# A change to a kernel

A Trainium2 kernel in raw Bass. Each change is traced through the code before it is run; then its result is given, and at the end why.

## The inputs

From the reference program:

~~~python
kernel_name = 'mk_gnn_preln_d2_gnn_r64_57b8d2'
~~~

The reference program's inputs, by name, type and shape:

~~~text
x: float32 [100000, 64]
src: int32 [25000]
dst: int32 [25000]
edge_attr_32: float32 [25000, 32]
L0_gnn_W_conv: float32 [64, 64]
L0_gnn_b_conv: float32 [64]
L0_gnn_W_res: float32 [64, 64]
L0_gnn_b_res: float32 [64]
L0_gnn_gamma: float32 [64]
L0_gnn_beta: float32 [64]
L1_gnn_W_m1: float32 [160, 80]
L1_gnn_b_m1: float32 [80]
L1_gnn_W_m2: float32 [80, 64]
L1_gnn_b_m2: float32 [64]
L1_gnn_W_c1: float32 [128, 96]
L1_gnn_b_c1: float32 [96]
L1_gnn_W_c2: float32 [96, 64]
L1_gnn_b_c2: float32 [64]
~~~

## The kernel

This version passes the check below. Parts that the changes do not touch are left out, as marked.

~~~python
from contextlib import ExitStack
import concourse.bass as bass
from concourse import mybir
F32 = mybir.dt.float32
BF16 = mybir.dt.bfloat16
I32 = mybir.dt.int32
ALU = mybir.AluOpType
ACT = mybir.ActivationFunctionType
AX = mybir.AxisListType.X
P = 128
D = 64
DE = 32
EJ = 4
EW = EJ * D
ER = 2 * EJ
EC = ER * D
EG = P * EJ
R = 16
RD = R * D
K = RD // P
STEP = P * R
# ... lines 22 to 29 left out
CUBIC0 = 20.35420036315918
SQUEEZE = 237.76480398581353
# ... lines 32 to 38 stand in the diff
PUTS_AHEAD = 18
LEAD = 3
# ... lines 41 to 46 stand in the diff
    def after(self, step, k=None):
        return step * self.incs + (self.incs if k is None else k)
    def part(self, eng, step, k):
        if step >= 0:
            eng.wait_ge(self.sem, step * self.incs + k)
    def done(self, eng, step):
        self.part(eng, step, self.incs)
class Slots:
    def __init__(self, sems, incs=16, before=0):
        self.sems, self.incs, self.before = sems, incs, before
    def of(self, step):
        return self.sems[(self.before + step) % len(self.sems)]
    def after(self, step):
        return ((self.before + step) // len(self.sems) + 1) * self.incs
    def done(self, eng, step):
        if step >= 0:
            eng.wait_ge(self.of(step), self.after(step))
    def all_done(self, eng, steps):
# ... lines 65 to 71 stand in the diff
    PT = (N - NS * STEP) // R
    NG = E // EG
    assert PT * R + NS * STEP == N and PT <= P and NG == NS and PT * EJ + NG * EG == E
    assert N < 1 << 20 and NS % 2 == 0
    S = NS + 1
    G = NG + 1
    PAIRS = NS // 2 + 1
    H1, H2 = 80, 96
    with ExitStack() as ctx:
        def sb(name, shape, dt=F32):
            return ctx.enter_context(nc.sbuf_tensor(name, shape, dt))
# ... lines 83 to 86 left out
        def stage(name, incs=1):
            return Stage(sem(name), incs)
        def slots(name, n, incs=16):
            return Slots([sem(f"{name}{q}") for q in range(n)], incs)
# ... lines 91 to 94 left out
        edge_agg = nc.dram_tensor("edge_agg", (G, P, EW), F32).ap()
        prev_row = nc.dram_tensor("prev_row", (E,), F32).ap()
        next_row = nc.dram_tensor("next_row", (E,), F32).ap()
        ident = sb("ident", [P, P])
# ... lines 99 to 109 left out
        wres2, wc1_node, wc1, wm2 = at["wres2"], at["wc1_node"], at["wc1"], at["wm2"][0:H1, :]
        wconv = at["wconv"][0:D + 1, :]
        wc2 = at["wc2"][0:H2 + 1, :]
        wm1, wm1_edge = at["wm1"], at["wm1_edge"]
        bres2, bm1, bm2, bc1, bc2 = at["bres2"], at["bm1"][0:H1, :], at["bm2"], at["bc1"][0:H2, :], at["bc2"]
# ... lines 115 to 123 left out
        xt = [sb(f"xt{q}", [P, RD]) for q in range(XS)]
        xc = [sb(f"xc{q}", [P, RD]) for q in range(CS)]
        sq = [sb(f"sq{q}", [P, RD]) for q in range(2)]
        hT = sb("hT", [P, RD])
        rT = [sb(f"rT{q}", [P, RD]) for q in range(2)]
        part = [sb(f"part{q}", [P, RD]) for q in range(4)]
# ... lines 130 to 135 stand in the diff
        rsum = sb("rsum", [P, 2 * S])
        rsq = sb("rsq", [P, S])
        stat = sb("stat", [P, 5, 2 * R + 2 * ER])
        flat = gout[1]
# ... lines 140 to 143 left out
        spare = cT[0][:, :, :].rearrange("p a n -> p (a n)")
        bias_rest = spare[0:D + 1, 0:2 * D].rearrange("p (i d) -> p i d", i=2)
        bias_part = spare[0:D + 1, 2 * D:5 * D].bitcast(BF16)[:, 0:3 * D].rearrange("p (i d) -> p i d", i=3)
# ... lines 147 to 159 stand in the diff
        mask = [same[0], same[1]] + [t_[:, q * EG:(q + 1) * EG] for t_ in (rb[0], rb[1], xc[0]) for q in range(2)]
        fillT = sums
        fill_b = sb("fill_b", [D + 1, 2 * D])
        attr = sb("attr", [P, EG])
        m1T, m2T = heT, xe[0:2]
# ... lines 165 to 172 stand in the diff
        gram_sum = sb("gram_sum", [P, 1])
        bnw = heT[0][:, :].rearrange("p (i d) -> p i d", d=D)
        W = [pb(f"banks{i}") for i in range(4)]
        def bank(i):
            return W[i // 2][:, (i % 2) * HALF:(i % 2 + 1) * HALF]
        bank_sum = bank(3)
# ... lines 179 to 186 left out
        s_b = sem("vector_bias_parts")
        s_put = sem("put_indices_ready")
        s_zero = sem("agg_rows_zeroed")
        s_bnd = sem("bn_vector")
# ... lines 191 to 205 left out
        X_st = slots("gathered_rows_stashed", GS)
        E_sm = slots("same_next_loaded", 2)
        E_ctr = stage("edge_centered", 2)
# ... lines 209 to 221 left out
        E_st = slots("edge_r_stored", 6)
        E_f = stage("agg_ready", 3)
        E_stat = stage("edge_stats_added")
        G_p = slots("agg_scattered", 4, 16 * EJ)
        G_a = slots("edge_agg_gathered", RS, 16 * EJ)
        Y_st = Slots(X_st.sems, before=G)
# ... lines 228 to 256 stand in the diff
        C_sq = stage("edge_x2_squared")
        C_ss = stage("edge_x2_squares_summed")
# ... lines 259 to 262 left out
        C_m1 = stage("message1_product")
# ... lines 264 to 268 left out
        C_cg = stage("edge_c_gelu")
        C_o = stage("pair_out_product")
# ... lines 271 to 277 stand in the diff
                return a[s * STEP:(s + 1) * STEP, :].rearrange("(p r) d -> p (r d)", r=R)
            return a[main:N, :].rearrange("(p r) d -> p (r d)", r=R)
        def nodes_of(s):
            return P if s < NS else PT
        def edges_of(g):
            return P if g < NG else PT
# ... lines 284 to 287 left out
        def is_step(s):
            return 0 <= s < S
        def is_group(g):
            return 0 <= g < G
        ROUNDS = LEAD + PAIRS + 2
        def node_pair(t_):
            if t_ < 0 or t_ in EDGES_ONLY:
                return [None, None]
            i = t_ - sum(1 for e in EDGES_ONLY if e < t_)
            return [s if is_step(s) else None for s in (2 * i, 2 * i + 1)]
        def edge_pair(t_):
            return 2 * (t_ - LEAD), 2 * (t_ - LEAD) + 1
        def gathered_by(us):
            n = (us - 12.0) / 11.8
# ... lines 302 to 309 stand in the diff
            return a.rearrange("p (r d) -> p r d", d=D)
        def side(a, k):
            return a.rearrange("p (j s d) -> p j s d", s=2, d=D)[:, :, k, :]
# ... lines 313 to 322 left out
        def _(sp):
            def load_x(s):
                A_ctr.done(sp, s - XS)
                p = nodes_of(s)
                sp.dma_start(xt[s % XS][0:p, :], dense_rows(x, s)).then_inc(A_x.of(s), 16)
# ... lines 328 to 357 left out
            def zero_rows(s):
                p = nodes_of(s)
                sp.dma_start(dense_rows(agg_rows, s), zero[0:p, :]).then_inc(s_zero, 16)
            stashed = 0
# ... lines 362 to 364 left out
            for t_ in range(ROUNDS):
# ... lines 366 to 368 left out
                stashed = stash_to(gathered_by(now))
# ... lines 370 to 380 left out
                if t_ >= LEAD:
                    stashed = stash_to(gathered_by(now + 9.0))
# ... lines 383 to 385 left out
                if t_ >= LEAD:
                    stashed = stash_to(gathered_by(now + 18.0))
            def load_rows(s):
                if s < XS:
                    sp.wait_ge(A_ctr.sem, A_ctr.after(S - 1))
# ... lines 391 to 399 stand in the diff
                    A_st.all_done(sp, S)
                elif s == 2:
                    sp.wait_ge(E_t.sem, E_t.after(G - 1))
                    sp.wait_ge(E_w.sem, E_w.after(G - 1))
                B_rb.done(sp, s - RB)
                p = nodes_of(s)
                sp.dma_start(blocks(rt[s % RB][:, :], p), blocks(r_rows[s], p)).then_inc(B_r.of(s), 16)
# ... lines 407 to 413 stand in the diff
                    E_st.all_done(sp, G)
# ... lines 415 to 422 stand in the diff
            def load_prev(g):
                C_ms.done(sp, g - MS)
# ... lines 425 to 433 stand in the diff
                    p = edges_of(g)
                    sp.wait_ge(G_a.of(g), G_a.after(g))
                    sp.dma_start(edge_agg[g][0:p, :], agg_ring[g % RS][0:p, :]).then_inc(Y_st.of(g), 16)
            stashed = 0
            for s in range(4):
                load_rows(s)
            for s in range(2):
# ... lines 441 to 467 stand in the diff
                a = 2 * i
# ... lines 469 to 479 stand in the diff
            C_put.all_done(sp, G)
        @block.gpsimd
        def _(pool):
            A = nc.gpsimd
            A.memset(ident[:, :], 0.0).then_inc(s_c, 1)
# ... lines 485 to 509 left out
            def put_agg(n):
                g = group_of(n)
                p = edges_of(g)
                G_p.done(pool, n - 4)
                pool.wait_ge(E_f.sem, E_f.after(n))
                waits_end()
                for j in range(EJ):
# ... lines 517 to 541 stand in the diff
                pool.wait_ge(C_fin.sem, C_fin.after(g))
                waits_end()
                for j in range(EJ):
                    scatter(out, idx_of(put_last, g, j, p), agg_of(g, p)[:, j * D:(j + 1) * D], C_put.of(g))
            for n in range(G):
# ... lines 547 to 549 left out
                if n == FIRST_PUT:
                    pool.wait_ge(s_put, 2)
                    pool.wait_ge(s_zero, 16 * S)
                if n > FIRST_PUT and (n - FIRST_PUT) % 3 == 0:
# ... lines 554 to 576 stand in the diff
                if g == last:
                    B_st.all_done(pool, S)
                due = min(g - 9, 2 * (g - last))
                while put < due:
# ... lines 581 to 586 left out
        def _(dve):
# ... lines 588 to 599 left out
            def in_stage(st, step):
                k = [0]
                def done(ins):
                    k[0] += 1
                    ins.then_inc(st.sem, 1)
                    st.part(dve, step, k[0])
# ... lines 606 to 611 left out
            def setup_weights():
                dve.wait_ge(s_w, 16)
                V.tensor_copy(bias_part[:, 0, :], bias_in).then_inc(s_b, 1)
                dve.wait_ge(s_b, 1)
                for i in range(2):
                    V.tensor_tensor(bias_rest[:, i, :], bias_rest[:, 0, :] if i else bias_in, bias_part[:, i, :],
                                    ALU.subtract).then_inc(s_b, 1)
                    dve.wait_ge(s_b, 2 + 2 * i)
                    V.tensor_copy(bias_part[:, i + 1, :], bias_rest[:, i, :]).then_inc(s_b, 1)
                    dve.wait_ge(s_b, 3 + 2 * i)
# ... lines 622 to 628 stand in the diff
                for k in range(2):
                    V.tensor_tensor(flat[0:FP, (3 + k) * FC:(4 + k) * FC], flat[0:FP, k * FC:(k + 1) * FC].bitcast(I32),
# ... lines 631 to 636 left out
                V.tensor_scalar(first[:, :], same_prev, -1.0, 1.0, ALU.mult, ALU.add).then_inc(s_v, 1)
                V.scalar_tensor_tensor(out=put_first[:, :], in0=same_prev, scalar=float(BEYOND), in1=dst_idx,
                                       op0=ALU.mult, op1=ALU.add).then_inc(s_put, 1)
                V.scalar_tensor_tensor(out=put_last[:, :], in0=same_next, scalar=float(BEYOND), in1=dst_idx,
                                       op0=ALU.mult, op1=ALU.add).then_inc(s_put, 1)
# ... lines 642 to 644 left out
            def sum_squares(total, squares, squared, step, st):
                squared.done(dve, step)
                V.tensor_reduce(total, rows(squares), AX, ALU.add).then_inc(st.sem, 1)
# ... lines 648 to 651 left out
            def subtract_mean(tile, source, total, st, step, k):
                V.tensor_reduce(total, rows(source), AX, ALU.add).then_inc(st.sem, 1)
                st.part(dve, step, k)
                V.scalar_tensor_tensor(out=rows(tile), in0=per_row(total), scalar=-1.0 / D, in1=rows(source),
                                       op0=ALU.mult, op1=ALU.add).then_inc(st.sem, 1)
            def relu_scale(tile, source, deviation, st):
                V.scalar_tensor_tensor(out=tile, in0=source, scalar=0.0, in1=per_row(deviation), op0=ALU.max,
                                       op1=ALU.mult).then_inc(st.sem, 1)
            def dstat(i, s, p):
                return stat[0:p, i, (s % 2) * R:(s % 2 + 1) * R]
# ... lines 662 to 676 left out
            def edge_score(n):
                p = edges_of(group_of(n))
                t_ = ec[n % 4][0:p, :]
# ... lines 680 to 758 left out
            def link(ins):
                c[0] += 1
                ins.then_inc(s_bnd, 1)
                dve.wait_ge(s_bnd, c[0])
            dve.wait_ge(A_relu.sem, A_relu.after(S - 1))
            dve.wait_ge(A_rsq.sem, A_rsq.after(S - 1))
# ... lines 765 to 791 left out
            def setup_fill():
# ... lines 793 to 796 left out
                dve.wait_ge(s_fill, 1)
# ... lines 798 to 848 stand in the diff
                dve.wait_ge(C_ft.sem, C_ft.after(g))
                dve.wait_ge(C_sm.of(g), C_sm.after(g))
                C_as.done(dve, g - 2)
                C_fs.done(dve, g - 1)
                carry = fillT[1 - g % 2][0:D, EG - 1:EG] if g else 0.0
                V.tensor_tensor_scan(fillT[g % 2][0:D, 0:c_], mask[g % MS][0:D, 0:c_], bank(0)[0:D, 0:c_], carry,
                                     ALU.mult, ALU.add).then_inc(C_fs.sem, 1)
# ... lines 856 to 861 left out
            def edge_h2(g):
                p = edges_of(g)
                t_ = ec[g % 4][0:p, :]
# ... lines 865 to 867 left out
                here = rows(agg_of(g, p))
                V.tensor_tensor(here, here, side(t_, 0), ALU.add).then_inc(C_h.sem, 1)
            def message_scan(g):
                c_ = edges_of(g) * EJ
                dve.wait_ge(C_g2.sem, C_g2.after(g))
                dve.wait_ge(C_sm.of(g), C_sm.after(g))
# ... lines 874 to 876 left out
                V.tensor_tensor_scan(pairT[g % 4][D:P, 0:c_], mask[g % MS][D:P, 0:c_], m2T[g % 2][D:P, 0:c_], carry,
                                     ALU.mult, ALU.add).then_inc(C_ms.sem, 1)
            def edge_final(g):
                p = edges_of(g)
                here = rows(agg_of(g, p))
# ... lines 882 to 889 left out
            for i in range(PAIRS + 3):
                a, b = 2 * i, 2 * i + 1
                pair = [g for g in (a, b) if is_group(g)]
# ... lines 893 to 920 left out
        def _(act):
            A = nc.scalar
            act.wait_ge(s_w, 16)
            def square(s, ready, summed, st):
                p = nodes_of(s)
                ready.done(act, s)
                summed.done(act, s - 2)
                A.activation(sq[s % 2][0:p, :], xc[s % CS][0:p, :], ACT.Square).then_inc(st.sem, 1)
# ... lines 929 to 1023 left out
                    copy_heT(b)
                    edge_exp(b)
# ... lines 1026 to 1088 stand in the diff
                act.wait_ge(C_t.sem, C_t.after(g))
                C_c.done(act, g - 4)
                C_ms.done(act, g - 3)
                if g == 0:
                    act.wait_ge(B_ss.sem, B_ss.after(S - 1))
                A.activation(pairT[g % 4][:, 0:c], bank(3)[:, 0:c], ACT.Copy).then_inc(C_tc.sem, 1)
            def copy_dst_x2(g):
# ... lines 1096 to 1106 stand in the diff
                C_ms.done(act, g - 2)
                if g == 0:
                    B_st.all_done(act, S)
                A.activation(m2T[g % 2][D:P, 0:c], bank(0)[D:P, 0:c], ACT.Gelu, bias=bm2[D:P, :])\
                 .then_inc(C_g2.sem, 1)
            def edge_gelu_c(g):
# ... lines 1113 to 1115 left out
                if g == 0:
                    act.wait_ge(B_rb.sem, B_rb.after(S - 1))
# ... lines 1118 to 1125 left out
            for i in range(PAIRS + 3):
# ... lines 1127 to 1131 left out
                    edge_gelu_c(u)
                if is_group(p):
                    edge_gelu1(p)
                if is_group(q):
                    copy_edge(q)
                if is_group(a):
                    edge_square(a, edges_of(a), C_f, C_ss, C_sq)
                    copy_dst_x2(a)
                if is_group(v):
                    edge_gelu_c(v)
# ... lines 1142 to 1154 left out
        def _(pe):
            T = nc.tensor
# ... lines 1157 to 1159 left out
            def transpose_h(s, b, to, st):
                p = nodes_of(s)
                for i in range(4):
                    c = (4 * b + i) * P
                    ins = T.transpose(to[:, c:c + p], xc[s % CS][0:p, c:c + P], ident[0:p, 0:p])
                ins.then_inc(st.sem, 1)
# ... lines 1166 to 1177 left out
            def transpose_weighted(n):
# ... lines 1179 to 1181 left out
                for j in range(EJ):
                    ins = T.transpose(bank(4 + n % 2)[0:D + 1, j * p:(j + 1) * p], weighted[n % 2][0:p, j, :],
                                      ident[0:p, 0:p])
                ins.then_inc(E_wt.sem, 1)
            def conv_product(n):
# ... lines 1187 to 1189 left out
                for j in range(EJ):
                    ins = T.matmul(bank(2 + 5 * (n % 2))[0:p, j * (D + 1):(j + 1) * (D + 1)], sums[n % 2][:, j * p:(j + 1) * p],
                                   wconv[:, :], start=(j == 0), stop=(j == EJ - 1))
                ins.then_inc(E_acc.sem, 1)
            def transpose_edges(n):
# ... lines 1195 to 1197 left out
                for j in range(EJ):
                    ins = T.transpose(bank(6)[:, j * P:j * P + p], ec[n % 4][0:p, j * P:(j + 1) * P], ident[0:p, 0:p])
                ins.then_inc(E_t.sem, 1)
            def edge_r_product(n):
# ... lines 1202 to 1208 left out
                T.matmul(bank(6)[0:p, :], ones16[:, 0:p], b_res, start=False, stop=True).then_inc(E_r.sem, 1)
            def edge_stats(n):
# ... lines 1211 to 1214 left out
                here, r_dst = agg_of(g, p), side(rr[n % 6][0:p, :], 0)
                T.matmul(bank_sum[:, 0:EW], ones[0:p, :], here, start=(n == 0), stop=False)
                for k in range(2):
                    two = here[:, k * P:(k + 1) * P]
                    T.matmul(bank_sum[:, EW:EW + P], two, r_dst[:, 2 * k:2 * k + 2, :], start=False, stop=False)
                    ins = T.matmul(bank_sum[:, EW + P:EW + 2 * P], two, two, start=False,
                                   stop=(n == G - 1 and k == 1))
                ins.then_inc(E_stat.sem, 1)
# ... lines 1223 to 1241 left out
                        conv_product(n - 2)
            pe.wait_ge(s_bnd, BN_PARTS)
# ... lines 1244 to 1264 stand in the diff
                if b:
                    pe.wait_ge(B_cg.sem, B_cg.after(s, 1))
# ... lines 1267 to 1294 stand in the diff
                if is_step(q):
                    transpose_h2(q, 0)
# ... lines 1297 to 1315 stand in the diff
            def sum_edges(g):
                p = edges_of(g)
                to = bank(1 + g % 2)[0:p, :]
                C_f.done(pe, g - 2)
                C_xd.done(pe, g - 2)
                if g == 0:
                    pe.wait_ge(B_ht.sem, B_ht.after(S - 1))
                    pe.wait_ge(s_fill, 6)
                pe.wait_ge(C_x.of(g), C_x.after(g))
                T.matmul(to, ident[0:p, 0:p], rr[g % 6][0:p, :], start=True, stop=False)
                pe.wait_ge(C_fs.sem, C_fs.after(g))
                for j in range(EJ):
                    ins = T.matmul(to[:, j * P:(j + 1) * P], fillT[g % 2][0:D + 1, j * p:(j + 1) * p], fill_b[:, :],
                                   start=False, stop=(j == EJ - 1))
                ins.then_inc(C_as.sem, 1)
            def transpose_pair(g):
# ... lines 1332 to 1334 left out
                if g == 0:
                    pe.wait_ge(B_ht.sem, B_ht.after(S - 1))
                for j in range(EJ):
                    ins = T.transpose(bank(3)[:, j * p:(j + 1) * p], ec[g % 4][0:p, j * P:(j + 1) * P], ident[0:p, 0:p])
                ins.then_inc(C_t.sem, 1)
            def message1(g):
                c = edges_of(g) * EJ
                k = (g % 4) * DE
                pe.wait_ge(C_ea.of(g), C_ea.after(g))
                C_g1.done(pe, g - 1)
                if g == 0:
                    pe.wait_ge(B_cg.sem, B_cg.after(S - 1))
                T.matmul(bank(5)[0:H1, 0:c], wm1_edge[k:k + DE, :], attr[k:k + DE, 0:c], start=True, stop=False)
                pe.wait_ge(C_tc.sem, C_tc.after(g))
                T.matmul(bank(5)[0:H1, 0:c], wm1[:, :], pairT[g % 4][:, 0:c], start=False, stop=True)\
                 .then_inc(C_m1.sem, 1)
# ... lines 1351 to 1362 left out
            def pair_out(k):
# ... lines 1364 to 1366 left out
                for g in range(2 * k, min(2 * k + 2, G)):
# ... lines 1368 to 1370 left out
                    ins = T.matmul(bank(6)[h:h + D, 0:c], wc2[0:H2, :], ecT[g % 2][0:H2, 0:c], start=True, stop=True)
                ins.then_inc(C_o.sem, 1)
            def pair_back(k):
# ... lines 1374 to 1379 left out
                for j in range(EJ):
                    ins = T.transpose(bank(7)[0:p, j * P:j * P + w], outT[k % 2][0:w, j * p:(j + 1) * p], ident[0:w, 0:w])
# ... lines 1382 to 1421 left out
BN_DONE = 29
# ... lines 1423 to 1451 left out
    return np.concatenate([out[name] for name, _ in PACKED], axis=1)
def edge_layout(src, dst):
    import numpy as np
    E = len(src)
    G = -(-E // EG)
# ... lines 1457 to 1460 left out
    idx = np.zeros((P, 4, G, EJ), np.int32)
    main = (G - 1) * EG
    idx[:, :, :G - 1] = four[:, :main].reshape(4, G - 1, EJ, P).transpose(3, 0, 1, 2)
    rest = four[:, main:E].reshape(4, EJ, -1)
# ... lines 1465 to 1470 stand in the diff
def kernel(**inputs):
    import numpy as np
    import concourse.bacc as bacc
# ... lines 1474 to 1479 stand in the diff
    for name, a in laid.items():
        a = np.ascontiguousarray(a)
# ... lines 1482 to 1487 left out
~~~

## The check

Each version is built for the chip and then run in the instruction-level simulator with its race detector on. The run must end, and the outputs must be finite and agree with the reference within bounds. A version can fail by a data race, a semaphore race, a deadlock, NaN or inf, wrong values, a read of memory that it has not written, or a refusal by the build. The simulator fills memory that was never written with NaN and refuses most reads of bytes that still belong to an earlier tile.

## Change 1, to the kernel above

~~~diff
--- before.py
+++ after.py
@@ -32,7 +32,8 @@
 NEWTON = 8
 XS = 6
 CS = 3
-RS = 4
+RS = 8
+HS = 5
 GS = 8
 XB = 8
 RB = 4
@@ -41,6 +42,7 @@
 FIRST_PUT = 30
 EDGES_ONLY = (9, 16, 23)
 MS = 8
+MI = 4
 class Stage:
     def __init__(self, sem, incs=1):
         self.sem, self.incs = sem, incs
@@ -65,7 +67,7 @@
         for s in range(max(0, steps - len(self.sems)), steps):
             self.done(eng, s)
 def program(nc, t, out):
-    x, eaT = t["x"], t["edge_attr_t"]
+    x, xT, eaT = t["x"], t["x_t"], t["edge_attr_t"]
     N = x.shape[0]
     E = eaT.shape[1]
     NS = N // STEP
@@ -130,6 +132,7 @@
         xb = xt + part[0:2]
         rt = rT + part[2:4]
         rb = [sb(f"rb{q}", [P, RD]) for q in range(2)]
+        cen = sb("cen", [P, P])
         cT = [sb(f"cT{b}", [H2 + 1, 2, HALF]) for b in range(2)]
         gout = [sb(f"gout{q}", [P, RD]) for q in range(2)]
         r_junk, zero = rb[0], rb[1]
@@ -147,13 +150,16 @@
         agg = sb("agg", [P, G * EW])
         xe = [part[q // 2][:, (q % 2) * EC:(q % 2 + 1) * EC] for q in range(4)]
         ec = [part[2 + q // 2][:, (q % 2) * EC:(q % 2 + 1) * EC] for q in range(4)]
-        esq = [sb(f"esq{q}", [P, EC]) for q in range(2)]
+        esq_pair = sb("esq_pair", [P, 2 * EC])
+        esq = [esq_pair[:, q * EC:(q + 1) * EC] for q in range(2)]
         rr = [sb(f"rr{q}", [P, EC]) for q in range(6)]
         prod = sb("prod", [P, EW])
         score = [sb(f"score{q}", [P, EJ]) for q in range(2)]
         weighted = [sb(f"weighted{q}", [P, EJ, D + 1]) for q in range(2)]
         sums = [sb(f"sums{q}", [D + 1, EG]) for q in range(2)]
-        heT = [sb(f"heT{q}", [P, EG]) for q in range(2)]
+        heT_pair = sb("heT_pair", [P, 2 * EG])
+        heT = [heT_pair[:, q * EG:(q + 1) * EG] for q in range(2)]
+        hx = [esq_pair, xc[0], xc[1], xc[2], heT_pair]
         inv = [sb(f"inv{q}", [P, EJ]) for q in range(2)]
         gram = sb("gram", [P, 2, P])
         same = [sb(f"same{q}", [P, EG]) for q in range(2)]
@@ -165,8 +171,11 @@
         ecT = [rT[0][:, q * EG:(q + 1) * EG] for q in range(2)]
         outT = [rT[1][:, q * EG:(q + 1) * EG] for q in range(2)]
         pairT = [sq[q // 2][:, (q % 2) * EG:(q % 2 + 1) * EG] for q in range(4)]
-        x_ring = [sb(f"x_ring{q}", [P, EC]) for q in range(2)] + [gout[0][:, 0:EC], gout[0][:, EC:2 * EC]] + xe
-        agg_ring = [sb(f"agg_ring{q}", [P, EW]) for q in range(RS)]
+        x_own = [sb(f"x_ring{q}", [P, EC]) for q in range(2)]
+        x_ring = x_own + [gout[0][:, 0:EC], gout[0][:, EC:2 * EC]] + xe
+        agg_in = [sb(f"agg_in{q}", [P, EW]) for q in range(MI)]
+        agg_ring = [sb(f"agg_ring{q}", [P, EW]) for q in range(RS // 2)] + \
+                   [t_[:, k * EW:(k + 1) * EW] for t_ in x_own for k in range(2)]
         bncol = sb("bncol", [P, 2])
         bnz = sb("bnz", [P, 2, D])
         bne = sb("bne", [P, D])
@@ -228,29 +237,29 @@
         B_x = Slots(A_x.sems, before=S)
         B_r = slots("r_loaded", RB)
         B_rb = stage("r_normed")
-        B_rt = stage("r_transposed")
-        B_f = stage("x2_centered", 3)
+        B_f = stage("x2_made")
+        B_cen = stage("x2_centered")
         B_sq = stage("x2_squared")
         B_ss = stage("x2_squares_summed")
         B_inv = stage("x2_deviations_inverted", NEWTON + 1)
         B_h = stage("h2_ready")
-        B_y = stage("h2_added_to_x2")
         B_t = stage("h2_transposed", 2)
         B_ht = stage("h2T_copied", 2)
         B_c = stage("c_product", 2)
         B_cg = stage("c_gelu", 2)
         B_o = stage("out_product", 2)
         B_og = stage("out_gelu", 2)
+        B_bk = stage("x2_and_out_rows_summed")
         B_fin = stage("final_row_ready")
         B_st = slots("final_rows_stored", XB)
         C_ld = Slots(E_st.sems, before=G)
-        C_ga = slots("gathered_agg_added", 4)
+        C_ga = slots("gathered_agg_loaded", MI)
         C_x = slots("edge_x_added", 4)
         C_ea = slots("edge_attr_loaded", 4)
         C_sm = slots("same_prev_loaded", MS)
         C_ft = stage("agg_transposed")
         C_fs = stage("agg_filled")
-        C_ra = stage("edge_r_scaled")
+        C_ra = stage("edge_r_scaled", 2)
         C_as = stage("edge_x2_summed")
         C_xd = stage("dst_x2_copied")
         C_f = stage("edge_x2_centered", 2)
@@ -271,7 +280,7 @@
         C_og = stage("pair_out_gelu")
         C_bt = stage("pair_out_transposed")
         C_fin = stage("dst_final_ready")
-        C_put = slots("final_rows_scattered", 4, 16 * EJ)
+        C_put = Slots(G_p.sems, 16 * EJ, before=G)
         main = NS * STEP
         def dense_rows(a, s):
             if s < NS:
@@ -302,8 +311,8 @@
             return max(0, min(G, int(n if n < FIRST_PUT else FIRST_PUT + 0.87 * (n - FIRST_PUT))))
         def round_start(t_):
             return 11.6 * min(t_, LEAD) + 24.6 * max(t_ - LEAD, 0)
-        def agg_groups(s):
-            return PUTS_AHEAD + s + 1 + (s + 1) // 6
+        def agg_gathered(i):
+            return max(0, min(G, 3 * i - 30))
         def blocks(a, p):
             return a if p == P else a.rearrange("f (k n) -> f k n", n=P)[:, :, 0:p]
         def rows(a):
@@ -391,9 +400,8 @@
                 elif s == XS:
                     sp.wait_ge(E_ctr.sem, E_ctr.after(G - 1))
                     X_st.all_done(sp, G)
-                B_st.done(sp, s - XB)
-                p = nodes_of(s)
-                sp.dma_start(xb[s % XB][0:p, :], dense_rows(x, s)).then_inc(B_x.of(s), 16)
+                B_bk.done(sp, s - XB)
+                sp.dma_start(xb[s % XB][:, :], xT[s]).then_inc(B_x.of(s), 16)
             def load_r(s):
                 if s == 0:
                     sp.wait_ge(A_rsq.sem, A_rsq.after(S - 1))
@@ -407,7 +415,7 @@
             def store_final(s):
                 sp.wait_ge(B_fin.sem, B_fin.after(s))
                 p = nodes_of(s)
-                sp.dma_start(dense_rows(out, s), xb[s % XB][0:p, :]).then_inc(B_st.of(s), 16)
+                sp.dma_start(dense_rows(out, s), hx[s % HS][0:p, :]).then_inc(B_st.of(s), 16)
             def load_edges(g):
                 C_as.done(sp, g - 6)
                 if g < 6:
@@ -415,8 +423,12 @@
                     sp.wait_ge(E_stat.sem, E_stat.after(G - 1))
                 p = edges_of(g)
                 sp.dma_start(rr[g % 6][0:p, :], edge_r[g][0:p, :]).then_inc(C_ld.of(g), 16)
+            def load_agg(g):
+                C_ra.part(sp, g - MI, 1)
+                p = edges_of(g)
+                sp.wait_ge(Y_st.of(g), Y_st.after(g))
+                sp.dma_start(agg_in[g % MI][0:p, :], edge_agg[g][0:p, :]).then_inc(C_ga.of(g), 16)
             def load_attr(g):
-                C_m1.done(sp, g - 4)
                 c = edges_of(g) * EJ
                 q = (g % 4) * DE
                 sp.dma_start(attr[q:q + DE, 0:c], eaT[:, g * EG:g * EG + c]).then_inc(C_ea.of(g), 16)
@@ -425,9 +437,9 @@
                 if g < 2:
                     sp.wait_ge(E_scan.sem, E_scan.after(G - 1))
                 elif g < MS:
-                    sp.wait_ge(B_rt.sem, B_rt.after(S - 1))
-                    sp.wait_ge(B_t.sem, B_t.after(S - 1))
-                    sp.wait_ge(B_y.sem, B_y.after(S - 1))
+                    B_f.done(sp, S - 1)
+                    if g >= MS - 2:
+                        B_st.all_done(sp, S)
                 load_same(mask[g % MS], prev_row, g, g, 0, P, C_sm)
             def stash_agg(g0, g1):
                 for g in range(g0, g1):
@@ -441,27 +453,28 @@
                 load_r(s)
             for s in range(4, XB):
                 load_rows(s)
-            for s in range(2, RB):
+            for s in range(2, RB + 2):
                 load_r(s)
             for i in range(PAIRS + 2):
                 a = 2 * i
-                for s in (a + RB, a + RB + 1):
+                for s in (a + RB + 2, a + RB + 3):
                     if is_step(s):
                         load_r(s)
+                for s in (a + 4, a + 5):
+                    if s >= XB and is_step(s):
+                        load_rows(s)
                 if i == PAIRS - 1:
                     for g in range(2):
                         load_prev(g)
                     for g in range(6):
                         if g < 4:
                             load_attr(g)
+                            load_agg(g)
                         load_edges(g)
-                for s in (a - 3, a - 2):
+                for s in (a - 4, a - 3):
                     if is_step(s):
                         store_final(s)
-                for s in (a - 5 + XB, a - 4 + XB):
-                    if s >= XB and is_step(s):
-                        load_rows(s)
-                due = min(G, max(stashed, agg_groups(min(a - 2, S - 1)) - G))
+                due = max(stashed, agg_gathered(i))
                 stash_agg(stashed, due)
                 stashed = due
             for i in range(PAIRS + 1):
@@ -469,11 +482,11 @@
                 if i == 0:
                     for g in range(2, 4):
                         load_prev(g)
-                for g, do in ((a + 6, load_edges), (a + 7, load_edges), (a + 4, load_prev), (a + 5, load_prev),
-                              (a + 4, load_attr), (a + 5, load_attr)):
+                for g, do in ((a + 4, load_agg), (a + 6, load_edges), (a + 5, load_agg), (a + 7, load_edges),
+                              (a + 4, load_prev), (a + 5, load_prev)):
                     if is_group(g):
                         do(g)
-                due = max(stashed, min(G, agg_groups(S - 1) - G + a + 3))
+                due = max(stashed, min(G, agg_gathered(PAIRS + 1) + a + 2))
                 stash_agg(stashed, due)
                 stashed = due
             B_st.all_done(sp, S)
@@ -517,25 +530,16 @@
                     scatter(agg_rows, idx_of(put_first, g, j, p), agg_of(g, p)[:, j * D:(j + 1) * D], G_p.of(n))
             def gather_agg(g):
                 p = edges_of(g)
+                if g == RS // 2:
+                    X_st.all_done(pool, G)
                 Y_st.done(pool, g - RS)
                 waits_end()
                 for j in range(EJ):
                     gather(agg_ring[g % RS][0:p, j * D:(j + 1) * D], agg_rows, idx_of(src_idx, g, j, p), G_a.of(g))
-            def add_agg(g):
-                p = edges_of(g)
-                pool.wait_ge(C_ld.of(g), C_ld.after(g))
-                pool.wait_ge(Y_st.of(g), Y_st.after(g))
-                A.dma_start(side(rr[g % 6][0:p, :], 1), rows(edge_agg[g][0:p, :]), accum_op=ALU.add)\
-                 .then_inc(C_ga.of(g), 16)
             def add_x(g):
                 p = edges_of(g)
                 C_ra.done(pool, g)
                 A.dma_start(rr[g % 6][0:p, :], edge_x[g][0:p, :], accum_op=ALU.add).then_inc(C_x.of(g), 16)
-            def add_h2(s):
-                p = nodes_of(s)
-                pool.wait_ge(B_h.sem, B_h.after(s))
-                here = xb[s % XB][0:p, :]
-                A.tensor_tensor(here, here, xc[s % CS][0:p, :], ALU.add).then_inc(B_y.sem, 1)
             def put_final(g):
                 p = edges_of(g)
                 C_put.done(pool, g - 4)
@@ -554,23 +558,16 @@
                     put_agg((n - FIRST_PUT) // 3 - 1)
             for n in range((G - 1 - FIRST_PUT) // 3, PUTS_AHEAD):
                 put_agg(n)
-            for s in range(S):
-                add_h2(s)
-                for n in range(agg_groups(s - 1), agg_groups(s)):
-                    if is_group(n):
-                        put_agg(n)
-                    if n == G:
-                        G_p.all_done(pool, G)
-                    if is_group(n - G):
-                        gather_agg(n - G)
-            ahead = agg_groups(S - 1) - G
+            for n in range(PUTS_AHEAD, G):
+                put_agg(n)
+            G_p.all_done(pool, G)
+            ahead = G - 6
             last = G - ahead
+            E_ctr.done(pool, G - 1)
+            for g in range(ahead):
+                gather_agg(g)
             put = 0
-            for g in range(2):
-                add_agg(g)
             for g in range(G):
-                if is_group(g + 2):
-                    add_agg(g + 2)
                 add_x(g)
                 if is_group(g + ahead):
                     gather_agg(g + ahead)
@@ -622,7 +619,13 @@
                 for i in range(3):
                     V.tensor_copy(bias16[32 * i:32 * i + 1, :, :],
                                   cols(bias_part[32 * i:32 * i + 1, i, :], K)).then_inc(s_b, 1)
+                V.memset(cen[:, :], 0.0).then_inc(s_b, 1)
+                dve.wait_ge(s_b, 9)
+                for q in range(2):
+                    V.memset(cen[q * D:q * D + D, q * D:q * D + D], -1.0 / D).then_inc(s_b, 1)
+                dve.wait_ge(s_b, 11)
                 dve.wait_ge(s_c, 2)
+                V.tensor_tensor(cen[:, :], cen[:, :], ident[:, :], ALU.add).then_inc(s_b, 1)
                 V.tensor_tensor(fold[:, :], ident[:, 0:D], ident[:, D:P], ALU.add).then_inc(s_b, 1)
             def setup_same():
                 dve.wait_ge(s_flat, 16)
@@ -798,51 +801,49 @@
                 V.tensor_tensor(fill_b[0:D, 0:D], ident[0:D, 0:D], bn[0:D, 0, :], ALU.mult).then_inc(s_fill, 1)
                 for k in range(2):
                     V.tensor_copy(fill_b[D:D + 1, k * D:(k + 1) * D], bn[D:D + 1, 1, :]).then_inc(s_fill, 1)
-            def x2_center(s):
-                p = nodes_of(s)
-                here = xb[s % XB][0:p, :]
+            def make_x2(s):
+                p = nodes_of(s)
+                here = blocks(xb[s % XB][:, :], p)
                 dve.wait_ge(B_x.of(s), B_x.after(s))
-                dve.wait_ge(B_rt.sem, B_rt.after(s))
-                V.tensor_tensor(here, W[0][0:p, :], here, ALU.add).then_inc(B_f.sem, 1)
-                dve.wait_ge(B_f.sem, B_f.after(s, 1))
-                B_t.done(dve, s - CS)
-                B_y.done(dve, s - CS)
-                B_sq.done(dve, s - 2)
-                subtract_mean(xc[s % CS][0:p, :], here, dstat(0, s, p), B_f, s, 2)
+                dve.wait_ge(B_rb.sem, B_rb.after(s))
+                V.tensor_tensor(here, here, blocks(rb[s % 2][:, :], p), ALU.add).then_inc(B_f.sem, 1)
+            def scale_h2(s):
+                p = nodes_of(s)
+                B_st.done(dve, s - HS)
+                relu_scale(rows(hx[s % HS][0:p, :]), rows(W[s % 2][0:p, :]), dstat(3, s, p), B_h)
             def final_rows(s):
                 p = nodes_of(s)
-                here = xb[s % XB][0:p, :]
-                dve.wait_ge(B_og.sem, B_og.after(s))
-                dve.wait_ge(B_y.sem, B_y.after(s))
-                V.tensor_tensor(here, here, gout[s % 2][0:p, :], ALU.add).then_inc(B_fin.sem, 1)
+                here = hx[s % HS][0:p, :]
+                dve.wait_ge(B_bk.sem, B_bk.after(s))
+                V.tensor_tensor(here, W[s % 2][0:p, :], here, ALU.add).then_inc(B_fin.sem, 1)
+            X_st.all_done(dve, G)
+            make_x2(0)
+            make_x2(1)
             for i in range(PAIRS + 2):
                 a, b = 2 * i, 2 * i + 1
                 pair = [s for s in (a, b) if is_step(s)]
-                if a in pair:
-                    x2_center(a)
-                if is_step(a - 3):
-                    final_rows(a - 3)
-                if b in pair:
-                    x2_center(b)
-                if a in pair:
-                    p = nodes_of(a)
-                    sum_squares(dstat(1, a, p), sq[0][0:p, :], B_sq, a, B_ss)
-                if b in pair:
-                    sum_squares(dstat(1, b, P), sq[1][:, :], B_sq, b, B_ss)
-                if is_step(a - 2):
-                    final_rows(a - 2)
+                for s in (a, b):
+                    if is_step(s - 4):
+                        final_rows(s - 4)
+                    if is_step(s + 2):
+                        make_x2(s + 2)
+                for s in pair:
+                    p = nodes_of(s)
+                    sum_squares(dstat(1, s, p), sq[s % 2][0:p, :], B_sq, s, B_ss)
                 if pair:
                     invert(i, nodes_of(pair[-1]), 0, R * len(pair), B_inv, B_ss, pair[-1])
                 for s in pair:
-                    p = nodes_of(s)
-                    t_ = rows(xc[s % CS][0:p, :])
-                    relu_scale(t_, t_, dstat(3, s, p), B_h)
+                    scale_h2(s)
                 if i == 1:
                     setup_fill()
             def scale_r(g):
                 p = edges_of(g)
                 here = rows(rr[g % 6][0:p, :])
+                to = side(rr[g % 6][0:p, :], 1)
+                dve.wait_ge(C_ld.of(g), C_ld.after(g))
                 dve.wait_ge(C_ga.of(g), C_ga.after(g))
+                V.tensor_tensor(to, to, rows(agg_in[g % MI][0:p, :]), ALU.add).then_inc(C_ra.sem, 1)
+                dve.wait_ge(C_ra.sem, C_ra.after(g, 1))
                 V.tensor_tensor(here, here, cols(bn[0:p, 0, :], ER), ALU.mult).then_inc(C_ra.sem, 1)
             def fill_scan(g):
                 c_ = edges_of(g) * EJ
@@ -1026,63 +1027,70 @@
             def norm_r(s):
                 p = nodes_of(s)
                 act.wait_ge(B_r.of(s), B_r.after(s))
-                B_rt.done(act, s - 2)
+                B_f.done(act, s - 2)
                 if s < 2:
                     act.wait_ge(A_rsq.sem, A_rsq.after(S - 1))
                     act.wait_ge(s_zero, 16 * S)
                 A.activation(blocks(rb[s % 2][:, :], p), blocks(rt[s % RB][:, :], p), ACT.Identity,
                              bias=bn2[:, 1:2], scale=bn2[:, 0:1]).then_inc(B_rb.sem, 1)
+            def square_x2(s):
+                p = nodes_of(s)
+                act.wait_ge(B_cen.sem, B_cen.after(s))
+                B_ss.done(act, s - 2)
+                A.activation(sq[s % 2][0:p, :], W[s % 2][0:p, :], ACT.Square).then_inc(B_sq.sem, 1)
             def gelu_c(s, b):
                 p = nodes_of(s)
                 act.wait_ge(B_c.sem, B_c.after(s, b + 1))
                 B_o.part(act, s - 1, b + 1)
-                A.activation(blocks(cT[b][0:H2, 0, :], p), blocks(bank(4)[0:H2, :], p), ACT.Gelu, bias=bc1[:, :])
-                A.activation(blocks(cT[b][0:H2, 1, :], p), blocks(bank(5)[0:H2, :], p), ACT.Gelu, bias=bc1[:, :])\
+                A.activation(blocks(cT[b][0:H2, 0, :], p), blocks(bank(5)[0:H2, :], p), ACT.Gelu, bias=bc1[:, :])
+                A.activation(blocks(cT[b][0:H2, 1, :], p), blocks(bank(6)[0:H2, :], p), ACT.Gelu, bias=bc1[:, :])\
                  .then_inc(B_cg.sem, 1)
             def gelu_out(s, b):
                 p = nodes_of(s)
                 c = slice(b * HALF, (b + 1) * HALF)
                 act.wait_ge(B_o.sem, B_o.after(s, b + 1))
-                B_fin.done(act, s - 2)
-                A.activation(gout[s % 2][0:p, c], bank(6 + b)[0:p, :], ACT.Gelu).then_inc(B_og.sem, 1)
+                B_bk.done(act, s - 2)
+                A.activation(blocks(gout[s % 2][:, c], p), blocks(bank(7), p), ACT.Gelu, bias=bc2[:, :])\
+                 .then_inc(B_og.sem, 1)
             def copy_h2T(s, b):
                 p = nodes_of(s)
                 c = slice(b * HALF, (b + 1) * HALF)
                 act.wait_ge(B_t.sem, B_t.after(s, b + 1))
                 B_c.part(act, s - 1, b + 1)
-                A.activation(blocks(hT[:, c], p), blocks(W[1][:, c], p), ACT.Copy).then_inc(B_ht.sem, 1)
+                A.activation(blocks(hT[:, c], p), blocks(bank(4), p), ACT.Copy).then_inc(B_ht.sem, 1)
             act.wait_ge(s_bnd, BN_DONE)
-            norm_r(0)
-            norm_r(1)
+            for s in range(4):
+                norm_r(s)
             for i in range(PAIRS + 1):
                 a, b = 2 * i, 2 * i + 1
                 p, q = a - 2, a - 1
                 if is_step(p):
                     copy_h2T(p, 0)
-                    copy_h2T(p, 1)
                     gelu_c(p, 0)
                 if is_step(a):
-                    square(a, B_f, B_ss, B_sq)
+                    square_x2(a)
+                if is_step(p):
+                    copy_h2T(p, 1)
+                if is_step(b):
+                    square_x2(b)
                 if is_step(p):
                     gelu_c(p, 1)
-                if is_step(a + 2):
-                    norm_r(a + 2)
+                if is_step(a + 4):
+                    norm_r(a + 4)
                 if is_step(p):
                     gelu_out(p, 0)
                 if is_step(q):
                     copy_h2T(q, 0)
-                if is_step(b):
-                    square(b, B_f, B_ss, B_sq)
                 if is_step(p):
                     gelu_out(p, 1)
                 if is_step(q):
+                    gelu_c(q, 0)
                     copy_h2T(q, 1)
-                    gelu_c(q, 0)
-                    gelu_c(q, 1)
-                if is_step(b + 2):
-                    norm_r(b + 2)
+                if is_step(b + 4):
+                    norm_r(b + 4)
                 if is_step(q):
                     gelu_out(q, 0)
+                    gelu_c(q, 1)
                     gelu_out(q, 1)
             def copy_edge(g):
                 c = edges_of(g) * EJ
@@ -1096,11 +1104,18 @@
                 p = edges_of(g)
                 act.wait_ge(C_f.sem, C_f.after(g))
                 A.activation(rows(agg_of(g, p)), side(bank(1 + g % 2)[0:p, :], 0), ACT.Copy).then_inc(C_xd.sem, 1)
+            def load_attr(g):
+                C_m1.done(act, g - 4)
+                c = edges_of(g) * EJ
+                q = (g % 4) * DE
+                A.dma_start(attr[q:q + DE, 0:c], eaT[:, g * EG:g * EG + c]).then_inc(C_ea.of(g), 16)
             def edge_gelu1(g):
                 c = edges_of(g) * EJ
                 act.wait_ge(C_m1.sem, C_m1.after(g))
                 C_m2.done(act, g - 2)
                 A.activation(m1T[g % 2][0:H1, 0:c], bank(5)[0:H1, 0:c], ACT.Gelu, bias=bm1[:, :]).then_inc(C_g1.sem, 1)
+                if is_group(g + 4):
+                    load_attr(g + 4)
             def edge_gelu2(g):
                 c = edges_of(g) * EJ
                 act.wait_ge(C_m2.sem, C_m2.after(g))
@@ -1244,21 +1259,29 @@
             pe.wait_ge(E_scan.sem, E_scan.after(G - 1))
             T.matmul(bank(4)[:, 0:P], ones[:, :], bnz[:, :, :].rearrange("p a d -> p (a d)"),
                      start=True, stop=True).then_inc(s_bnp, 1)
-            def transpose_r(s):
-                p = nodes_of(s)
-                pe.wait_ge(B_rb.sem, B_rb.after(s))
-                B_f.part(pe, s - 1, 1)
+            def center_x2(s):
+                p = nodes_of(s)
+                pe.wait_ge(B_f.sem, B_f.after(s))
+                if s < 4:
+                    B_h.done(pe, s - 2)
+                B_fin.done(pe, s - 4)
                 if s == 0:
                     pe.wait_ge(A_relu.sem, A_relu.after(S - 1))
                 for k in range(K):
-                    ins = T.transpose(W[0][0:p, k * P:(k + 1) * P], rb[s % 2][:, k * P:k * P + p], ident[:, :])
-                ins.then_inc(B_rt.sem, 1)
+                    ins = T.matmul(W[s % 2][0:p, k * P:(k + 1) * P], xb[s % XB][:, k * P:k * P + p], cen[:, :],
+                                   start=(k % 4 == 0), stop=(k % 4 == 3))
+                ins.then_inc(B_cen.sem, 1)
             def transpose_h2(s, b):
+                p = nodes_of(s)
                 pe.wait_ge(B_h.sem, B_h.after(s))
-                B_ht.part(pe, s - 1, b + 1)
-                if s == 0:
-                    pe.wait_ge(s_bnd, BN_DONE)
-                transpose_h(s, b, W[1], B_t)
+                if b:
+                    pe.wait_ge(B_ht.sem, B_ht.after(s, 1))
+                else:
+                    B_ht.done(pe, s - 1)
+                for i in range(4):
+                    c = (4 * b + i) * P
+                    ins = T.transpose(bank(4)[:, i * P:i * P + p], hx[s % HS][0:p, c:c + P], ident[0:p, 0:p])
+                ins.then_inc(B_t.sem, 1)
             def c_product(s, b):
                 p = nodes_of(s)
                 pe.wait_ge(B_ht.sem, B_ht.after(s, b + 1))
@@ -1267,28 +1290,47 @@
                 else:
                     B_cg.done(pe, s - 1)
                 for i in range(2):
-                    ins = T.matmul(blocks(bank(4 + i)[0:H2, :], p), wc1_node[i * D:i * D + D, :],
+                    ins = T.matmul(blocks(bank(5 + i)[0:H2, :], p), wc1_node[i * D:i * D + D, :],
                                    blocks(hT[i * D:i * D + D, b * HALF:(b + 1) * HALF], p), start=True, stop=True)
                 ins.then_inc(B_c.sem, 1)
             def out_product(s, b):
                 p = nodes_of(s)
-                to = bank(6 + b)
                 pe.wait_ge(B_cg.sem, B_cg.after(s, b + 1))
-                B_og.part(pe, s - 1, b + 1)
-                for i in range(8):
-                    ins = T.matmul(to[0:p, i * D:i * D + D], cT[b][:, i % 2, (i // 2) * P:(i // 2) * P + p],
-                                   wc2[:, :], start=(i == 0), stop=(i == 7))
+                if b:
+                    pe.wait_ge(B_og.sem, B_og.after(s, 1))
+                else:
+                    B_og.done(pe, s - 1)
+                for i in range(2):
+                    ins = T.matmul(blocks(bank(7)[i * D:i * D + D, :], p), wc2[0:H2, :], blocks(cT[b][0:H2, i, :], p),
+                                   start=True, stop=True)
                 ins.then_inc(B_o.sem, 1)
-            transpose_r(0)
-            for i in range(PAIRS + 1):
+            def sum_back(s):
+                p = nodes_of(s)
+                if is_step(s + 2):
+                    pe.wait_ge(B_h.sem, B_h.after(s + 2))
+                B_og.done(pe, s)
+                for k in range(K):
+                    to = W[s % 2][0:p, k * P:(k + 1) * P]
+                    T.matmul(to, xb[s % XB][:, k * P:k * P + p], ident[:, :], start=(k % 4 == 0), stop=False)
+                    ins = T.matmul(to, gout[s % 2][:, k * P:k * P + p], ident[:, :], start=False, stop=(k % 4 == 3))
+                ins.then_inc(B_bk.sem, 1)
+            for i in range(PAIRS + 2):
                 a, b = 2 * i, 2 * i + 1
                 p, q = a - 2, a - 1
+                if is_step(a - 4):
+                    sum_back(a - 4)
                 if is_step(p):
                     transpose_h2(p, 0)
+                if is_step(b - 4):
+                    sum_back(b - 4)
+                if is_step(p):
+                    c_product(p, 0)
+                if is_step(a):
+                    center_x2(a)
+                if is_step(p):
                     transpose_h2(p, 1)
-                    c_product(p, 0)
                 if is_step(b):
-                    transpose_r(b)
+                    center_x2(b)
                 if is_step(p):
                     c_product(p, 1)
                     out_product(p, 0)
@@ -1297,19 +1339,16 @@
                 if is_step(p):
                     out_product(p, 1)
                 if is_step(q):
+                    c_product(q, 0)
                     transpose_h2(q, 1)
-                    c_product(q, 0)
-                if is_step(a + 2):
-                    transpose_r(a + 2)
-                if is_step(q):
+                    out_product(q, 0)
                     c_product(q, 1)
-                    out_product(q, 0)
                     out_product(q, 1)
             def fill_transpose(g):
                 p = edges_of(g)
                 C_fs.done(pe, g - 1)
                 if g == 0:
-                    pe.wait_ge(B_f.sem, B_f.after(S - 1, 1))
+                    B_fin.done(pe, S - 1)
                 for j in range(EJ):
                     ins = T.transpose(bank(0)[0:D, j * p:(j + 1) * p], agg_of(g, p)[:, j * D:(j + 1) * D], ident[0:p, 0:p])
                 ins.then_inc(C_ft.sem, 1)
@@ -1465,6 +1504,15 @@
     idx[:rest.shape[2], :, G - 1] = rest.transpose(2, 0, 1)
     windows = np.stack([pad[k:E + k].reshape(FP, FC) for k in range(3)], axis=1)
     return idx.reshape(P, 4, G * EJ), windows
+def feature_major(x):
+    import numpy as np
+    N = len(x)
+    NS = N // STEP
+    tiles = np.zeros((NS + 1, P, K, 2, D), np.float32)
+    tiles[:NS] = x[:NS * STEP].reshape(NS, P, K, 2, D)
+    rest = x[NS * STEP:].reshape(-1, K, 2, D)
+    tiles[NS, :len(rest)] = rest
+    return tiles.transpose(0, 3, 4, 2, 1).reshape(NS + 1, P, RD)
 _INS = ["x", "src", "dst", "edge_attr_32", "L0_gnn_W_conv", "L0_gnn_b_conv", "L0_gnn_W_res", "L0_gnn_b_res",
         "L0_gnn_gamma", "L0_gnn_beta", "L1_gnn_W_m1", "L1_gnn_b_m1", "L1_gnn_W_m2", "L1_gnn_b_m2",
         "L1_gnn_W_c1", "L1_gnn_b_c1", "L1_gnn_W_c2", "L1_gnn_b_c2"]
@@ -1474,6 +1522,7 @@
     from concourse.bass_utils import run_bass_kernel_spmd as run
     nc = bacc.Bacc("TRN2", target_bir_lowering=False, num_devices=1)
     laid = {"x": np.asarray(inputs["x"]), "edge_attr_t": np.asarray(inputs["edge_attr_32"]).T}
+    laid["x_t"] = feature_major(np.asarray(inputs["x"]))
     laid["weights"] = packed_weights({name: np.asarray(inputs[name]) for name in _INS[4:]})
     laid["edge_idx"], laid["dst_windows"] = edge_layout(np.asarray(inputs["src"]), np.asarray(inputs["dst"]))
     arrays, aps = {}, {}
~~~

### Trace

1. The hunks in order.
- RS 4 to 8; new HS=5, MI=4; input `xT`, made by `feature_major`.
- New SBUF `cen`, `esq_pair`, `heT_pair`, `agg_in`; `hx = [esq_pair, xc[0], xc[1], xc[2], heT_pair]`; `agg_ring[4:8]` are views of `x_own`.
- Stages: B_rt and B_y removed; B_f 1 increment; B_cen and B_bk new; C_ra 2 increments; C_put shares G_p's semaphores.
- SP: `load_rows` loads xT and waits B_bk(s-8); `store_final` reads hx; `load_agg` new; `load_attr` loses its wait; load order changed.
- Pool: `add_agg` and `add_h2` removed; all puts first, then gathers.
- DVE: `cen` setup on s_b; `make_x2` on xb[s%XB]; `scale_h2`, `final_rows` on W[s%2]; `scale_r` adds agg_in.
- ACT: `square_x2` from W; gelu on banks 5, 6, 7; copy from bank 4; `load_attr` after `edge_gelu1`.
- PE: `center_x2`, `sum_back` on W[s%2]; banks 4 to 7 reassigned.

2. Can the node loops progress? ACT runs norm_r(0..3) first. norm_r(2) needs B_f(0) and r2; DVE runs make_x2(0) and (1) up front. SP `load_r(4)` waits B_rb(0), which is met. DVE trip 0: make_x2(2), (3), then sum_squares(0) needs square_x2(0), which needs center_x2(0), which needs only B_f(0). PE trip 2: sum_back(0) waits B_h(2) (DVE trip 1) and B_og(0) (ACT trip 1). center_x2(4) waits B_fin(0), the first item of DVE trip 2, which needs sum_back(0). make_x2(8) in DVE trip 3 needs load_rows(8), issued in SP trip 2 behind B_bk(0). SP trip 2 first issues load_r(10), (11), waiting B_rb(7); norm_r(7) is in ACT trip 1 and needs B_f(5) from DVE trip 1. No cycle in these waits.

3. Reuse of W[s%2]. The sequence on W[0] is center(0), square/scale(0), center(2), scale(2), sum_back(0), final(0), center(4), scale(4), sum_back(2). center(2) is held by `B_h.done(pe, s - 2)`; B_h(0) follows sum_squares(0), which waited B_sq(0), so ACT's read is over. center(4) waits B_fin(0), which follows B_bk(0), which waited B_h(2). sum_back(2) waits B_h(4), and center(4) had already waited final(0). For the last steps, sum_back(S-1) waits B_og(S-1); final(S-3) precedes scale_h2 only where center(S-1) waits B_fin(S-5). sum_back(S-3) waits B_h(S-1). sum_back(S-1) on the same W then overwrites what final(S-3) reads.

4. That last pair in numbers. S is odd; write S-1=2m. sum_back(2m-2) is in PE trip m+1 and sum_back(2m) in trip m+2, both on W[0]. In mid-loop, sum_back(s) waits B_h(s+2), and scale_h2(s+2) stands after final_rows(s-2) on DVE in the same trip, via center(s+2) waiting B_fin(s-2). For s=2m, `is_step(s + 2)` is false, so only `B_og.done(pe, s)` remains.
- DVE `final_rows(2m-2)` reads W[0] in DVE trip m+1, after B_bk(2m-2).
- B_og(2m) comes from ACT trip m+1 with p=2m. Its waits: B_t(2m) (PE, from B_h(2m), DVE trip m), B_c, B_o, and `B_bk.done(act, s - 2)`. None is B_fin(2m-2).
- PE trip m+1: sum_back(2m-2), transpose_h2(2m,0), sum_back(2m-3), c_product, no center_x2 since a=2m+2 is no step, out_product. sum_back(2m-3) has s+2=2m-1, waiting B_h(2m-1) from DVE trip m-1.
- So PE's latest knowledge of DVE is B_h(2m), from trip m, earlier than final_rows(2m-2) in trip m+1. Through ACT: square_x2 of trip m+1 is absent; norm_r(a+4) is absent. The last norm_r(2m) waits B_f(2m-2), earlier still.
- PE trip m+2 opens with sum_back(2m), `T.matmul(to, xb[...], ident, start=(k % 4 == 0))` into W[0][0:PT], with no wait on B_fin(2m-2).
PE's write of W[0] is unordered against DVE's read in final_rows(2m-2). The same holds on W[1]: sum_back(2m-1) has s+2=2m+1, no step, waits only B_og(2m-1), and overwrites W[1] while final_rows(2m-3), also DVE trip m+1, may read it. PAIRS=m+1 gives trips up to m+2; in trip m+2, b-4=2m+1 is no step. In trip m+1, a-4=2m-2 and b-4=2m-1, so step 4's "sum_back(2m-3)" in that trip is mislabelled.

5. Correction of the trips. sum_back(a-4), sum_back(b-4): trip m+1 holds 2m-2 and 2m-1; trip m holds 2m-4 and 2m-3; trip m+2 holds 2m. DVE likewise: final_rows(2m-3) is in trip m, before scale_h2(2m). PE trip m+1 runs sum_back(2m-2) with wait B_h(2m) ahead of sum_back(2m-1), so final(2m-3) is complete in DVE order; W[1] is closed by that wait. final_rows(2m-2) stays in DVE trip m+1, after B_h(2m). sum_back(2m-1) waits B_og(2m-1) only, from ACT trip m. sum_back(2m) therefore still has no path from B_fin(2m-2): the write-after-read on banks 0 and 1 remains. The only printed B_fin wait on PE after that is `fill_transpose(0)`, which follows the loop. The hazard exists for every NS.

6. s_b counts. Five increments, then three for bias16 make 8; the memset makes 9, two more 11, the add 12, fold 13. PE's waits on s_b are left out; if a threshold of 9 was kept, it can be met by a different instruction. Not decidable from the printed lines. The read of `cen` by PE is ordered through B_f, later on DVE.

7. hx aliases. scale_h2(0) writes esq_pair and scale_h2(4) heT_pair, after the BN chain on DVE; the earlier readers are in omitted lines. Reuse is held by `B_st.done(dve, s - HS)`; the store follows final(s-5), B_bk and B_og, hence the transposes. mask on xc[0] is held by `B_st.all_done` for g>=6; mask on rb by `B_f.done(sp, S - 1)`. Edge-phase writes of esq and m1T against the last stores rest on omitted lines.

8. Banks 4 to 7. transpose_h2 b=1 waits B_ht(s,1), b=0 waits B_ht(s-1). out_product waits B_og in the same way; its two matmuls write partitions 0:64 and 64:128, different quadrants, so both `start=True` are independent as the Trainium skill, PSUM, states. c_product banks 5 and 6 wait B_cg. gout is held by `B_bk.done(act, s - 2)`. In sum_back, start on k=0 and k=4 clears each bank once; later k overwrite, then add.

9. Tail values. xT's pad columns are zero; rb and gout are used only through `blocks` or `k*P:k*P+p`, all written.

10. agg path. `load_agg` waits Y_st(g) and C_ra part 1 of g-4; at trip PAIRS-1 it needs groups 0..3 stashed, agg_gathered(PAIRS-2)>=4, which needs PAIRS>=14; FIRST_PUT=30 implies G>30, PAIRS>=16. x_own reuse waits X_st.all_done at g=4. C_put starts after `G_p.all_done`. add_x waits both C_ra increments.

11. Weighing. The fault of steps 4 and 5 is certain in the printed lines: sum_back(S-1) writes W[0] with nothing ordering it after final_rows(S-3). The s_b threshold is possible and earlier but unseen. The PE lines inside the loop are all printed. The race detector should report a data race on PSUM banks 0 and 1 at the end of the node phase.

Verdict before the run: it fails with a data race (chance of passing: 10 in 100).

### Result

The version failed with a data race.

~~~text
PsumBankConflict: PSUM bank conflict (core 0): PE WRITE(banks0) and the earlier DVE READ(banks0) both use PSUM bank 0, partitions 0-31, and nothing orders them: the earlier instruction is DVE instruction #1467 and engine PE is only synchronized with DVE instructions through #1466.
Prior Instruction I-6200 : DVE TensorTensor wait:S[x2_and_out_rows_summed]>=47 out=[dt.float32@xc0_set:[[1024, 128], [1, 1024]]] in=[dt.float32@banks0_set:[[1024, 128], [1, 1024]], dt.float32@xc0_set:[[1024, 128], [1, 1024]]] op=AluOpType.add  update:S[final_row_ready]++1
Current Instruction I-17110 :  PE Matmult wait:S[out_gelu]>=98 out=[dt.float32@banks0_set:[[1024, 106], [1, 128]]] in=[dt.float32@ident_set:[[128, 128], [1, 128]], dt.float32@xt0_set:[[1024, 128], [1, 106]]] start_tensor_calc=True stop_tensor_calc=False tile_size=(128, 128) tile_position=(0, 0) 
~~~

## Trying a fix

Steps 4 and 5 found it: `out_gelu`>=98 is `sum_back(48)`, last since its output has 106 partitions; `x2_and_out_rows_summed`>=47 is `final_rows(46)`. `sum_back` lacks `B_fin(s - 2)` there. Likewise, ACT rewrites `esq_pair` and `heT_pair` without waiting for stores 45 and 44.

~~~diff
--- before.py
+++ after.py
@@ -313,5 +313,5 @@
             return 11.6 * min(t_, LEAD) + 24.6 * max(t_ - LEAD, 0)
         def agg_gathered(i):
-            return max(0, min(G, 3 * i - 30))
+            return max(0, min(G - 6, 3 * i - 30))
         def blocks(a, p):
             return a if p == P else a.rearrange("f (k n) -> f k n", n=P)[:, :, 0:p]
@@ -1093,4 +1093,7 @@
                     gelu_c(q, 1)
                     gelu_out(q, 1)
+            for s in range(S - HS, S):
+                if s % HS in (0, HS - 1):
+                    B_st.done(act, s)
             def copy_edge(g):
                 c = edges_of(g) * EJ
@@ -1309,4 +1312,6 @@
                 if is_step(s + 2):
                     pe.wait_ge(B_h.sem, B_h.after(s + 2))
+                else:
+                    B_fin.done(pe, s - 2)
                 B_og.done(pe, s)
                 for k in range(K):
~~~

`B_fin(46)` needs only the earlier `sum_back(46)`, so that wait closes the race without a cycle. Stores 44 and 45 precede SP's remaining stashes. A hidden deadlock is also removed: stashing group 47 in the node loop needed `add_x(4)`, whose `load_agg(4)` SP issues later; the cap G - 6 matches Pool's `ahead`, and the edge loop then stashes two per trip. Left-out edge lines, likely free of such faults, remain the risk. Chance of passing: 74 in 100.

The patched version passed the check.

The passing run confirms the whole patch; it was not run on a chip. The `else` wait cures the reported race, though for `sum_back(47)` it is redundant. The ACT waits and the G - 6 cap were not tested alone, and the ACT waits lean on left-out lines for the edge-phase write of `esq_pair` and for any existing waits; the write of `heT_pair` is printed, as `m1T` in `edge_gelu1`. They stand ahead of all edge work on ACT; if no left-out line of ACT writes `heT_pair` earlier, the wait for store 44 could move to `edge_gelu1`.

## Why change 1 failed

The rule comes from the code: `W[s % 2]` is reused every two steps, so `sum_back(s)` must follow `final_rows(s - 2)`, which reads it. The guard `if is_step(s + 2):` drops that order at the end. `sum_back` is new; the earlier kernel held its writes of `W[0]` with `B_f.part(pe, s - 1, 1)`.

A chip is exposed whenever the Vector engine lags (not run): the Trainium skill, PSUM — Partial Sum Buffer, states that a TensorE write and a VectorE read of one bank and quadrant at once raise a collision error and the read returns wrong data.

The trace in hindsight. Steps 4 and 5 decided it; m = 24. Step 4 had two false statements, both corrected in step 5: "The same holds on W[1]" (`B_h(48)` covers `final_rows(45)`), and "sum_back(2m-3)" in trip m+1 (it is 2m-1 = 47).

Steps 6 and 7 rested on left-out lines; step 10 inferred PAIRS from `FIRST_PUT` (it is 25). The `s_b` doubt did not fire, and the patched version has the same counts. For the open point of step 7, the patched version adds waits on the stores of steps 44 and 45; no run shows whether they were needed. Step 2 said that `center_x2(0)` needs only `B_f(0)`; it also waits on `A_relu`. Step 3 named the wrong row in "final(S-3) precedes scale_h2 only where center(S-1) waits B_fin(S-5)": that wait puts `final_rows(S-5)` before `scale_h2(S-1)`, while `final_rows(S-3)` comes after it on DVE, as steps 4 and 5 say.

Step 10 missed the likely later deadlock that the forecast names. No run showed it, since the race was reported first and the patch removed both.

To carry over. When the reuse of a PSUM buffer is protected only by a wait on a later step under a guard such as `is_step(s + 2)`, run the last steps by hand and find which wait orders the write after the previous reader once the guard is false.
